# A change to a kernel

A Trainium2 kernel in Tile for eight cores. Each change is traced through the code before it is run; then its result is given, and at the end why.

## The inputs

From the reference program:

~~~python
kernel_name = 'mk_early_fusion_d1_tok_img1024_r4_37cdb2'
~~~

The reference program's inputs, by name, type and shape, before any split over the cores:

~~~text
x: bfloat16 [4, 5, 128, 128]
txt: bfloat16 [4, 512, 256]
L0_tok_W: bfloat16 [320, 256]
L0_tok_gamma: bfloat16 [256]
L0_attn_norm_w: bfloat16 [256]
L0_attn_Wq: bfloat16 [256, 1024]
L0_attn_Wkv: bfloat16 [256, 2048]
L0_attn_Wout: bfloat16 [1024, 256]
L0_attn_Wg: bfloat16 [256, 16]
L0_ffn_gate_w: bfloat16 [256, 8]
L0_ffn_w1: bfloat16 [8, 256, 1024]
L0_ffn_w2: bfloat16 [8, 1024, 256]
~~~

## The kernel

This version passes the check below.

~~~python
from contextlib import ExitStack
import concourse.bass as bass
import concourse.tile as tile
from concourse import mybir
from concourse.libnrt import PhysicalAddress, logical_to_physical_core_id
from concourse.masks import make_identity
from concourse.replica_groups import get_dma_mask_from_physical
BF = mybir.dt.bfloat16
FH = mybir.dt.float16
F32 = mybir.dt.float32
ACTF = mybir.ActivationFunctionType
ALU = mybir.AluOpType
AX = mybir.AxisListType
PSUM = bass.MemoryType.PSUM
ORDERED = {mybir.EngineType.PE, mybir.EngineType.DVE, mybir.EngineType.Activation}
POOL = mybir.EngineType.Pool
SP = mybir.EngineType.SP
P = 128
NT = 6
NCORES = 8
SLOTS = 192
EPS = 1e-5
RMS_EPS = 1.1920928955078125e-07
CHUNKS = ((0, 2), (2, 4), (4, 6))
SHIFT, SAFE_MIN, SAFE_MAX = 18.0, 1e-30, 1e30
SCORE = 100.0
def input_shard_spec():
    b = ("core_a", "core_b")
    return {
        "x": (b, None, None, None),
        "txt": (b, None, None),
        "L0_attn_Wq": (None, "hbm"),
        "L0_attn_Wout": ("hbm", None),
        "L0_attn_Wg": (None, "hbm"),
        "L0_ffn_w1": ("hbm", None, None),
        "L0_ffn_w2": ("hbm", None, None),
    }
def on_act(e, j):
    return j < NT - 1 or e != 2
def in_turn(*steps):
    steps = list(steps)
    while steps:
        for step in list(steps):
            try:
                next(step)
            except StopIteration:
                steps.remove(step)
def rank_of(arm):
    return arm.logical % NCORES
def route(arm, rank):
    logical = arm.logical - arm.logical % NCORES + rank
    phys = logical_to_physical_core_id(logical, arm.node_id_4, trn_type="TRN2")
    pa = PhysicalAddress.from_phys(phys, node_id=arm.node_id_4)
    return pa.pnc, pa.rid, get_dma_mask_from_physical(int(arm) % 128, phys)
def kernel(tc: tile.TileContext, ins: dict, outs: list) -> None:
    with ExitStack() as est:
        Kernel(tc, ins, outs[0], est).run()
class Kernel:
    def __init__(self, tc, ins, out, est):
        self.tc, self.nc, self.ins, self.out, self.est = tc, tc.nc, ins, out, est
        self.cp = est.enter_context(tc.tile_pool(name="const", bufs=1))
        self.wp = est.enter_context(tc.tile_pool(name="work", bufs=3))
        self.groups = [list(range(NCORES))]
    def run(self):
        tc, cp = self.tc, self.cp
        self.recv = cp.tile([P, NT, 256], FH, name="recv")
        self.recv2 = cp.tile([P, NT, 256], FH, name="recv2")
        self.fin = cp.tile([P, 4, NT, 256], BF, name="fin")
        self.flags = cp.tile([P, NCORES, 16], F32, name="flags")
        self.nc.vector.memset(self.recv2[:].rearrange("p j c -> p (j c)").bitcast(F32), 0.0)
        shared = [self.recv[:], self.recv2[:], self.fin[:], self.flags[:]]
        self.true_max = False
        with tc.collective(replica_groups=self.groups, shared_outs=shared, sems=NT + 2 * len(CHUNKS) + 1) as cc:
            self.cc = cc
            self.loads()
            self.consts()
            self.layer()
        unsafe = self.nc.values_load(self.flag[0:1, 0:1], min_val=0, max_val=1)
        with tc.If(unsafe > 0):
            self.again()
    def again(self):
        tc, nc, cp = self.tc, self.nc, self.cp
        self.true_max = True
        self.unlimit = cp.tile([P, 1], F32, name="unlimit")
        nc.vector.reciprocal(out=self.unlimit[:], in_=self.limit[:])
        nc.vector.tensor_scalar(out=self.unlimit[:], in0=self.unlimit[:], scalar1=0.125, scalar2=None, op0=ALU.mult)
        self.headsel = cp.tile([8, 8, P], BF, name="headsel")
        nc.gpsimd.memset(self.headsel[:], 1.0)
        nc.gpsimd.affine_select(
            out=self.headsel[:], in_=self.headsel[:], compare_op=ALU.is_equal, fill=0.0, base=0,
            pattern=[[-1, 8], [0, P]], channel_multiplier=1,
        )
        shared = [self.recv[:], self.recv2[:], self.fin[:]]
        with tc.collective(replica_groups=self.groups, shared_outs=shared, sems=NT + 2 * len(CHUNKS)) as cc:
            self.cc = cc
            self.layer()
    def layer(self):
        tc = self.tc
        with tc.tile_pool(name="ps_a", bufs=4, space=PSUM) as self.sp, tc.tile_pool(
            name="ps_m", bufs=2, space=PSUM
        ) as self.mp, tc.tile_pool(name="ps_g", bufs=2, space=PSUM) as self.gp:
            with tc.tile_pool(name="pt", bufs=22) as self.ptp:
                if not self.true_max:
                    self.alloc()
                with tc.manual_schedule(engines=ORDERED):
                    self.stages()
            with tc.tile_pool(name="ep", bufs=1, reuse_waits="tile") as ep:
                self.moe(ep)
    def stages(self):
        fast = not self.true_max
        groups = [(i, g) for i in range(NT) for g in range(i + 1)]
        slots = [[] for _ in range(len(groups) + 12)]
        for i in range(NT):
            first, last = i * (i + 1) // 2, i * (i + 1) // 2 + i
            for slot, step, args in (
                (first + (i + 2) // 2, self.values, (i, 0)),
                (last + 1, self.values, (i, 1)),
                (last + 3, self.turn_values, (i,)),
                (last + 4, self.project, (i,)),
                (last + 8, self.residual, (i,)),
                (last + 9, self.turn_residual, (i,)),
                (last + 10, self.gate, (i,)),
                (last + 11, self.keys, (i,)),
                (last + 13, self.turn_keys, (i,)),
                (last + 14, self.keep_keys, (i,)),
            ):
                if slot < len(groups) - 2:
                    slots[slot].insert(0 if i == NT - 1 else len(slots[slot]), (step, args))
        self.blk = [{} for _ in range(NT)]
        self.kept = {}
        if fast:
            self.tokens()
        else:
            self.scores(*groups[0])
            self.scores(*groups[1])
        for n in range(len(groups)):
            if n + 2 < len(groups):
                self.scores(*groups[n + 2])
            in_turn(*(step(*args) for step, args in slots[n]))
            if fast and n == 4:
                self.late_consts()
        self.tail()
    def tail(self):
        l = NT - 1
        c = [self.compare(j) for j in range(NT)]
        v, g3, k3, t3 = self.values(l, 1), self.gate(l - 2), self.keys(l - 2), self.turn_keys(l - 2)
        tv, pj = self.turn_values(l, 6), self.project(l)
        r4, tr4, g4 = self.residual(l - 1), self.turn_residual(l - 1, 2), self.gate(l - 1, 4)
        k4, t4 = self.keys(l - 1), self.turn_keys(l - 1, 12)
        r5, tr5, g5, k5, t5 = self.residual(l), self.turn_residual(l), self.gate(l), self.keys(l), self.turn_keys(l, 12)
        n = [self.count(j, 4 if j == l - 1 else 0) for j in range(l)]
        f0, f1 = self.finish(0), self.finish(1)
        x0, x1 = self.gather(0, 6), self.gather(1)
        def go(*steps):
            for step in steps:
                next(step, None)
        hn = [self.normal(j) for j in range(NT)]
        go(c[0], c[0], v, self.keep_keys(l - 3), g3, v, g3, v, g3, v)
        go(c[0], c[0], c[1], c[1])
        go(tv, k3, k3, k3, tv)
        go(c[1], c[1], t3, c[2], pj, self.keep_keys(l - 2), hn[0], c[2], r4, pj)
        go(tr4, r4, tr4, r4, r4, c[2], c[2])
        go(n[0], g4, g4, n[0], n[0], n[0], hn[1])
        go(c[3], g4, n[1], n[1], n[1], n[1], c[3], c[3], c[3], hn[2])
        go(k4, k4, k4, t4, r5, tr5, self.keep_keys(l - 1), r5, tr5, r5, r5, c[4], g5, n[2], g5, n[2], n[2], n[2])
        go(g5, c[4], c[4], hn[3])
        go(k5, k5, k5, t5, c[4], n[3], hn[4], self.keep_keys(l))
        go(c[5], n[3], n[3], n[3], c[5])
        go(hn[5], n[4], n[4], n[4], n[4], f0, f0, f0)
        go(*([f0] * NT), c[5])
        self.last = c[5]
        warm = self.wp.tile([P, 1], F32, name="warm")
        self.nc.scalar.activation(out=warm[:], in_=self.kept["G", l][0][:, 1, 3:4], func=ACTF.Gelu)
        u0 = self.up(0)
        go(x0, f1, x0, f1, f1, f1, f1, f1, x0, *([f1] * NT), u0, u0, c[5], x1, u0, x1, u0, x1)
        in_turn(self.up(1))
        if not self.true_max:
            self.send_check()
    def bank(self, pool, name, spins, dtype=F32):
        ps = pool.tile([P, 512], F32, name=name)
        for _ in range(spins):
            self.nc.tensor.matmul(
                ps[:, 0:256], lhsT=self.ident[:], rhs=self.w16["q"][:, 0, 0:256], start=True, stop=True
            )
        return ps[:].bitcast(dtype)
    def limiter(self):
        nc, cp, wp = self.nc, self.cp, self.wp
        ps = self.mp.tile([P, 2], F32, name="misc")
        nc.tensor.matmul(ps[:], lhsT=self.onesf[:], rhs=self.squares[:], start=True, stop=True)
        tot = wp.tile([P, 2], F32, name="tot")
        nc.vector.tensor_copy(out=tot[:], in_=ps[:])
        prod = wp.tile([P, 1], F32, name="prod")
        nc.vector.tensor_scalar(
            out=prod[:], in0=tot[:, 0:1], scalar1=tot[:, 1:2], scalar2=1e-30, op0=ALU.mult, op1=ALU.add
        )
        nc.gpsimd.tensor_tensor(out=prod[:], in0=prod[:], in1=self.mhalf[:, 0:1], op=ALU.pow)
        self.limit = cp.tile([P, 1], F32, name="limit")
        nc.vector.tensor_scalar(
            out=self.limit[:], in0=prod[:], scalar1=32.0 * SCORE, scalar2=1.0, op0=ALU.mult, op1=ALU.min
        )
    def send_check(self):
        nc, wp, cc = self.nc, self.wp, self.cc
        l = self.lall[:].rearrange("p i h -> p (i h)")
        ok = wp.tile([P, 2, NT * 8], F32, name="ok")
        nc.vector.tensor_scalar(out=ok[:, 0], in0=l, scalar1=1.0 / SAFE_MAX, scalar2=None, op0=ALU.is_ge)
        nc.vector.scalar_tensor_tensor(
            out=ok[:, 1], in0=l, scalar=1.0 / SAFE_MIN, in1=ok[:, 0], op0=ALU.is_le, op1=ALU.mult
        )
        mine = wp.tile([P, 16], F32, name="mine")
        nc.vector.memset(mine[:], 0.0)
        nc.vector.tensor_reduce(out=mine[:, 0:1], in_=ok[:, 1], axis=AX.X, op=ALU.min)
        nc.vector.scalar_tensor_tensor(
            out=mine[:, 0:1], in0=self.limit[:], scalar=1.0, in1=mine[:, 0:1], op0=ALU.is_ge, op1=ALU.mult
        )
        cc.remote_dma_broadcast_einops(
            self.flags[:], mine[:], remote_sem=cc.sems[NT + 2 * len(CHUNKS)], repeat="R p f -> S p R f"
        )
    def read_check(self):
        nc, cp, wp, cc = self.nc, self.cp, self.wp, self.cc
        cc.wait_inc(cc.sems[NT + 2 * len(CHUNKS)], 16, acquire=[self.flags[:]])
        ok = wp.tile([P, 1], BF, name="okall")
        nc.vector.tensor_reduce(out=ok[:], in_=self.flags[:, :, 0], axis=AX.X, op=ALU.min)
        ps = self.gp.tile([1, 1], F32, name="post")
        nc.tensor.matmul(ps[:], lhsT=ok[:], rhs=self.ones[:, 0:1], start=True, stop=True)
        self.flag = cp.tile([1, 1], mybir.dt.int32, name="flag")
        nc.vector.tensor_scalar(out=self.flag[:], in0=ps[:], scalar1=P - 0.5, scalar2=None, op0=ALU.is_lt)
    def minus_max(self, i):
        nc, wp, tok, nb = self.nc, self.wp, slice(i * P, (i + 1) * P), i + 1
        neg = wp.tile([P, 8], BF, name="neg")
        for h in range(8):
            m, r = h // 2, slice(64 * (h % 2), 64 * (h % 2) + 64)
            mx = wp.tile([P, 3], F32, name="rowmax")
            nc.vector.memset(mx[:], -3.0e38)
            for c in range(0, i, 4):
                n = min(4, i - c) * P
                ps = self.sp.tile([P, 512], F32, name="sps")
                nc.tensor.matmul(
                    ps[:, 0:n], lhsT=self.qT[r, m, tok], rhs=self.kT[r, m, c * P : c * P + n], start=True, stop=True
                )
                nc.vector.tensor_reduce(out=mx[:, c // 4 : c // 4 + 1], in_=ps[:, 0:n], axis=AX.X, op=ALU.max)
            ps = self.sp.tile([P, P], F32, name="sps")
            nc.tensor.matmul(ps[:], lhsT=self.qT[r, m, tok], rhs=self.kT[r, m, tok], start=True, stop=True)
            own = wp.tile([P, P], F32, name="diag")
            nc.vector.tensor_copy(out=own[:], in_=ps[:])
            nc.gpsimd.affine_select(
                out=own[:], in_=own[:], compare_op=ALU.is_ge, fill=-3.0e38, base=0, pattern=[[-1, P]],
                channel_multiplier=1,
            )
            nc.vector.tensor_reduce(out=mx[:, 2:3], in_=own[:], axis=AX.X, op=ALU.max)
            nc.vector.tensor_reduce(out=neg[:, h : h + 1], in_=mx[:], axis=AX.X, op=ALU.max, negate=True)
        ps = self.mp.tile([8, P], BF, name="misc")
        nc.tensor.transpose(ps[:], neg[:], self.identb[:])
        rows = wp.tile([8, P], BF, name="negT")
        nc.vector.tensor_copy(out=rows[:], in_=ps[:])
        return rows
    def loads(self):
        nc, ins, cp = self.nc, self.ins, self.cp
        x = ins["x"]
        self.x3 = x3 = cp.tile([40, 2048], BF, name="x3")
        def image(c, eng):
            eng.dma_start(
                out=x3[c * 8 : (c + 1) * 8, :].rearrange("p (i w) -> p i w", i=16),
                in_=x[0, c].rearrange("(i p) w -> p i w", p=8),
            )
        self.txt_sb = cp.tile([P, 4, 256], BF, name="txt_sb")
        nc.gpsimd.dma_start(out=self.txt_sb[:], in_=ins["txt"][0].rearrange("(j p) d -> p j d", p=P))
        self.tokw = cp.tile([40, 8, 256], BF, name="tokw")
        nw = cp.tile([P, 2], BF, name="nw")
        self.gamma = cp.tile([P, 256], BF, name="gamma")
        wq = cp.tile([P, 2, 512], BF, name="wq")
        wk = cp.tile([P, 2, 512], BF, name="wk")
        wv = cp.tile([P, 2, 512], BF, name="wv")
        wg = cp.tile([P, 2, 8], BF, name="wg")
        wkv = ins["L0_attn_Wkv"].rearrange("(k p) d -> p k d", p=P)
        nc.scalar.dma_start(out=self.tokw[:], in_=ins["L0_tok_W"].rearrange("(k q) d -> k q d", q=8))
        for c in range(5):
            image(c, (nc.sync, nc.scalar)[c % 2])
        nc.sync.dma_start(out=nw[:], in_=ins["L0_attn_norm_w"].rearrange("(k p) -> p k", p=P))
        nc.sync.dma_start(out=wq[:], in_=ins["L0_attn_Wq"].rearrange("(k p) d -> p k d", p=P))
        para = nc.scalar.partition_id() % 2
        nc.scalar.dma_start(out=wk[:], in_=wkv[:, :, bass.ds(para * 512, 512)])
        nc.sync.dma_start(
            out=self.gamma[:], in_=ins["L0_tok_gamma"][:].unsqueeze(0).broadcast_to([P, 256])
        )
        nc.scalar.dma_start(out=wv[:], in_=wkv[:, :, bass.ds(para * 512 + 1024, 512)])
        par = nc.sync.partition_id() % 2
        nc.gpsimd.dma_start(out=wg[:], in_=ins["L0_attn_Wg"].rearrange("(k p) d -> p k d", p=P))
        self.warm = cp.tile([P, 1], F32, name="warm0")
        nc.vector.memset(self.warm[:], 0.0)
        self.nw, self.nwf = nw, cp.tile([P, 2], F32, name="nwf")
        self.raw = {"q": wq, "k": wk, "v": wv, "g": wg}
        self.w16 = {n: cp.tile([P, 2, 8 if n == "g" else 512], FH, name="w16" + n) for n in "qkvg"}
        self.squares = cp.tile([P, 2], F32, name="squares")
        self.wo = cp.tile([P, 4, 256], BF, name="wo")
        nc.sync.dma_start(out=self.wo[:], in_=ins["L0_attn_Wout"].rearrange("(k p) d -> p k d", p=P))
        self.gw = cp.tile([P, 2, 8], BF, name="gw")
        gwv = ins["L0_ffn_gate_w"].rearrange("(k p) d -> p k d", p=P)
        nc.sync.dma_start(out=self.gw[:, :, 0:4], in_=gwv[:, :, bass.ds(par * 4, 4)])
        nc.sync.dma_start(out=self.gw[:, :, 4:8], in_=gwv[:, :, bass.ds(4 - par * 4, 4)])
        self.w1 = cp.tile([P, 4, 2, 1024], BF, name="w1")
        self.w2 = cp.tile([P, 4, 8, 256], BF, name="w2")
        for e in range(4):
            nc.sync.dma_start(out=self.w1[:, e], in_=ins["L0_ffn_w1"][e].rearrange("(k p) h -> p k h", p=P))
            nc.sync.dma_start(out=self.w2[:, e], in_=ins["L0_ffn_w2"][e].rearrange("(k p) c -> p k c", p=P))
    def fold(self, name):
        nc = self.nc
        src, dst = self.raw[name], self.w16[name]
        for k in range(2):
            w = self.nwf[:, k : k + 1]
            if name in "qv":
                nc.scalar.activation(out=dst[:, k], in_=src[:, k], func=ACTF.Copy, scale=w)
            else:
                eng = nc.vector if name == "k" else nc.gpsimd
                eng.tensor_scalar(out=dst[:, k], in0=src[:, k], scalar1=w, scalar2=None, op0=ALU.mult)
    def square(self, name):
        sq, n = self.wp.tile([P, 2, 256], FH, name="sq"), "qk".index(name)
        self.nc.scalar.activation(
            out=sq[:], in_=self.w16[name][:, :, ::2], func=ACTF.Square, accum_out=self.squares[:, n : n + 1]
        )
    def consts(self):
        nc, cp = self.nc, self.cp
        self.mhalf = cp.tile([P, 4], F32, name="mhalf")
        nc.gpsimd.memset(self.mhalf[:], -0.5)
        self.onesf = cp.tile([P, P], F32, name="onesf")
        nc.gpsimd.memset(self.onesf[:], 1.0)
        self.ident = cp.tile([P, P], FH, name="ident")
        make_identity(nc, self.ident[:])
        self.vv = cp.tile([P, NT, 8, 65], FH, name="vv")
        nc.gpsimd.memset(self.vv[:, :, :, 64:65], 2.0)
        self.kk = cp.tile([P, NT, 2, 4, 32], FH, name="kk")
        nc.vector.memset(self.kk[:], 1.0)
        nc.gpsimd.memset(self.kk[:, :, 1, :, 2:4], -1.0)
        self.kT2 = cp.tile([P, 2, NT * P], FH, name="kT2")
        tie = cp.tile([P, 2, 4, 32], BF, name="tie")
        nc.gpsimd.memset(tie[:], 2.0**-16)
        pidx = cp.tile([P, 4], F32, name="pidx")
        nc.gpsimd.iota(pidx[:], [[0, 4]], base=0, channel_multiplier=1, allow_small_or_imprecise_dtypes=True)
        for n, sign in ((0, 1.0), (1, -1.0)):
            nc.gpsimd.tensor_scalar(
                out=tie[:, n, :, n], in0=pidx[:], scalar1=sign * 2.0**-16, scalar2=None, op0=ALU.mult
            )
        self.tie = tie
        self.tieT = cp.tile([P, 2, P], BF, name="tieT")
        self.mean256 = cp.tile([P, P], BF, name="mean256")
        nc.gpsimd.memset(self.mean256[:], 1.0 / 256)
        self.identb = cp.tile([P, P], BF, name="identb")
        make_identity(nc, self.identb[:])
        self.iota = cp.tile([P, SLOTS], BF, name="iota")
        nc.gpsimd.iota(
            self.iota[:], [[1, SLOTS]], base=0, channel_multiplier=0, allow_small_or_imprecise_dtypes=True
        )
        self.alpha = cp.tile([P, NT, 4], F32, name="alpha")
        self.beta = cp.tile([P, NT, 4], F32, name="beta")
        nc.gpsimd.memset(self.alpha[:], 0.5)
        for j in range(NT):
            rows = [
                (64.0 * (j + 1) if on_act(e, j) else 0.0) - 1.0
                + sum(64 if on_act(e, k) else 128 for k in range(j + 1, NT))
                for e in range(4)
            ]
            for e in range(4):
                if not on_act(e, j):
                    nc.gpsimd.memset(self.alpha[:, j, e : e + 1], 1.0)
            for v in sorted(set(rows)):
                where = [e for e in range(4) if rows[e] == v]
                step = where[1] - where[0] if len(where) > 1 else 1
                if where == list(range(where[0], where[-1] + 1, step)):
                    nc.gpsimd.memset(self.beta[:, j, where[0] : where[-1] + 1 : step], v)
                else:
                    for e in where:
                        nc.gpsimd.memset(self.beta[:, j, e : e + 1], v)
        self.ones = cp.tile([P, 2], BF, name="ones")
        nc.gpsimd.memset(self.ones[:, 0:1], 1.0)
        nc.gpsimd.memset(self.ones[:, 1:2], 0.5)
    def norm_stats(self, srcs, name, bias, scale):
        nc, wp, n = self.nc, self.wp, len(srcs)
        mv = wp.tile([P, n, 2], F32, name=name + "_mv")
        st = wp.tile([P, n, 6], F32, name=name + "_st")
        for k, src in enumerate(srcs):
            nc.vector.bn_stats(out=st[:, k], in_=src)
        for k in range(n):
            nc.vector.bn_aggr(out=mv[:, k], in_=st[:, k])
        ve = wp.tile([P, n], F32, name=name + "_ve")
        nc.vector.tensor_scalar(out=ve[:], in0=mv[:, :, 1], scalar1=scale, scalar2=bias, op0=ALU.mult, op1=ALU.add)
        rs = wp.tile([P, n], F32, name=name + "_rs")
        nc.gpsimd.tensor_tensor(out=rs[:], in0=ve[:], in1=self.mhalf[:, 0:n], op=ALU.pow)
        return [(mv[:, k, 0:1], rs[:, k : k + 1]) for k in range(n)]
    def mean_var(self, src, name, mv=None):
        nc, wp = self.nc, self.wp
        st = wp.tile([P, 6], F32, name=name + "_st")
        nc.vector.bn_stats(out=st[:], in_=src)
        if mv is None:
            mv = wp.tile([P, 2], F32, name=name + "_mv")[:]
        nc.vector.bn_aggr(out=mv, in_=st[:])
        return mv
    def normalize(self, out, src, mean, rstd):
        self.nc.vector.tensor_scalar(
            out=out, in0=src, scalar1=mean, scalar2=rstd, op0=ALU.subtract, op1=ALU.mult
        )
    def transpose2(self, dst, src, pool, name):
        nc = self.nc
        tp = pool.tile([P, 2, P], FH, name=name)
        for k in range(2):
            nc.tensor.transpose(tp[:, k], src[:, k * P : (k + 1) * P], self.ident[:])
        nc.vector.tensor_copy(out=dst, in_=tp[:])
    def tokens(self):
        nc, cp = self.nc, self.cp
        h0i = cp.tile([P, 2, 256], F32, name="h0i")
        self.h0 = [h0i[:, 0], h0i[:, 1]] + [self.txt_sb[:, j] for j in range(4)]
        x3v = self.x3[:].rearrange("k (n q) -> k n q", q=8)
        hps, T = [], range(2, NT)
        for j in range(2):
            hp = self.sp.tile([P, 256], F32, name="sps")
            for q in range(8):
                nc.tensor.matmul(
                    hp[:], lhsT=x3v[:, j * P : (j + 1) * P, q], rhs=self.tokw[:, q], start=q == 0, stop=q == 7
                )
            hps.append(hp)
        nc.scalar.activation(out=self.warm[:], in_=self.warm[:], func=ACTF.Exp)
        nc.scalar.copy(out=self.nwf[:], in_=self.nw[:])
        stats = self.norm_stats([self.h0[j] for j in T], "ln1", RMS_EPS * EPS, 1.0 + RMS_EPS)
        self.fold("q")
        self.square("q")
        mv0 = self.image_mean(hps[0])
        xn = [self.centred(self.h0[j], *stats[j - 2]) for j in (2, 3)]
        self.fold("k")
        self.square("k")
        self.fold("v")
        self.fold("g")
        st0 = self.image_stats(*mv0)
        self.turn(2, xn[0])
        mv1 = self.image_mean(hps[1])
        self.turn(3, xn[1])
        self.limiter()
        self.qkv(2)
        x0 = self.centred(mv0[1][:], *st0[:2])
        xn += [self.centred(self.h0[j], *stats[j - 2]) for j in (4, 5)]
        self.turn(0, x0)
        st1 = self.image_stats(*mv1)
        self.qkv(3)
        self.turn(4, xn[2])
        self.qkv(0)
        x1 = self.centred(mv1[1][:], *st1[:2])
        self.turn(5, xn[3])
        self.scores(0, 0)
        self.qkv(4)
        self.turn(1, x1)
        self.qkv(5)
        self.qkv(1)
        self.scores(1, 0)
        for j, (mv, st) in enumerate(((mv0, st0), (mv1, st1))):
            nc.gpsimd.tensor_scalar(out=h0i[:, j], in0=mv[1][:], scalar1=st[2], scalar2=None, op0=ALU.mult)
    def late_consts(self):
        nc, cp = self.nc, self.cp
        gps = self.mp.tile([P, 8], F32, name="misc")
        for k in range(2):
            nc.tensor.matmul(gps[:], lhsT=self.mean256[:], rhs=self.gw[:, k], start=k == 0, stop=k == 1)
        self.gwc = cp.tile([P, 2, 8], FH, name="gwc")
        for k in range(2):
            nc.vector.tensor_tensor(out=self.gwc[:, k], in0=self.gw[:, k], in1=gps[:], op=ALU.subtract)
        tp = self.mp.tile([P, 2, P], BF, name="misc")
        for n in range(2):
            nc.tensor.transpose(tp[:, n], self.tie[:, n].rearrange("p e c -> p (e c)"), self.identb[:])
        nc.vector.tensor_copy(out=self.tieT[:], in_=tp[:])
    def image_mean(self, hp):
        nc, wp = self.nc, self.wp
        mv = self.mean_var(hp[:], "tok")
        u = wp.tile([P, 256], F32, name="u")
        nc.vector.scalar_tensor_tensor(
            out=u[:], in0=hp[:], scalar=mv[:, 0:1], in1=self.gamma[:], op0=ALU.subtract, op1=ALU.mult
        )
        ve = wp.tile([P, 2], F32, name="tok_ve")
        nc.vector.tensor_scalar(out=ve[:, 0:1], in0=mv[:, 1:2], scalar1=EPS, scalar2=None, op0=ALU.add)
        t = wp.tile([P, 1], F32, name="tok_t")
        nc.vector.tensor_scalar(
            out=t[:], in0=mv[:, 1:2], scalar1=RMS_EPS * EPS, scalar2=RMS_EPS * EPS * EPS, op0=ALU.mult, op1=ALU.add
        )
        return t, u, ve
    def image_stats(self, t, u, ve):
        nc, wp = self.nc, self.wp
        mu = self.mean_var(u[:], "tokg")
        nc.vector.scalar_tensor_tensor(
            out=ve[:, 1:2], in0=mu[:, 1:2], scalar=1.0 + RMS_EPS, in1=t[:], op0=ALU.mult, op1=ALU.add
        )
        rs = wp.tile([P, 2], F32, name="tok_rs")
        nc.gpsimd.tensor_tensor(out=rs[:], in0=ve[:], in1=self.mhalf[:, 0:2], op=ALU.pow)
        return mu[:, 0:1], rs[:, 1:2], rs[:, 0:1]
    def centred(self, src, mean, rs):
        xn = self.wp.tile([P, 256], FH, name="xn", bufs=4)
        self.normalize(xn[:], src, mean, rs)
        return xn
    def turn(self, j, xn):
        self.transpose2(self.xT[:, :, j * P : (j + 1) * P], xn, self.mp, "misc")
    def alloc(self):
        cp = self.cp
        self.xT = cp.tile([P, 2, NT * P], FH, name="xT")
        self.qT = cp.tile([P, 4, NT * P], FH, name="qT")
        self.kT = cp.tile([P, 4, NT * P], FH, name="kT")
        self.gtanh = cp.tile([P, NT, 8], F32, name="gtanh")
        self.lall = cp.tile([P, NT, 8], F32, name="lall")
        self.own = cp.tile([P, NT, 256], FH, name="own")
        self.hn = cp.tile([P, NT, 256], FH, name="hn")
        self.h1 = cp.tile([P, NT, 256], FH, name="h1")
        self.oh = cp.tile([P, NT, 4, SLOTS], FH, name="oh")
        self.xin = cp.tile([P, 4, 2, SLOTS], FH, name="xin")
        self.hTe = cp.tile([P, 4, 8, SLOTS], FH, name="hTe")
        self.rank = cp.tile([P, 4, NT], F32, name="rank")
    def qkv(self, i):
        nc, tok = self.nc, slice(i * P, (i + 1) * P)
        for name, dst in (("q", self.qT), ("k", self.kT)):
            ps = self.sp.tile([P, 4, P], F32, name="sps")
            w = self.w16[name]
            for m in range(4):
                for k in range(2):
                    nc.tensor.matmul(
                        ps[:, m], lhsT=w[:, k, m * P : (m + 1) * P], rhs=self.xT[:, k, tok], start=k == 0, stop=k == 1
                    )
            if name == "q":
                nc.scalar.mul(out=dst[:, :, tok], in_=ps[:], mul=self.limit[:])
            else:
                nc.vector.tensor_copy(out=dst[:, :, tok], in_=ps[:])
        ps = self.sp.tile([P, 512], F32, name="sps")
        for k in range(2):
            nc.tensor.matmul(ps[:], lhsT=self.xT[:, k, tok], rhs=self.w16["v"][:, k], start=k == 0, stop=k == 1)
        copy = nc.vector.tensor_copy if i < 2 else nc.scalar.copy
        copy(out=self.vv[:, i, :, 0:64], in_=ps[:].rearrange("p (h d) -> p h d", h=8))
        gp = self.mp.tile([P, 8], F32, name="misc")
        for k in range(2):
            nc.tensor.matmul(gp[:], lhsT=self.xT[:, k, tok], rhs=self.w16["g"][:, k], start=k == 0, stop=k == 1)
        nc.scalar.activation(out=self.gtanh[:, i], in_=gp[:], func=ACTF.Tanh, scale=0.5)
    def scores(self, i, g):
        nc, nb = self.nc, i + 1
        if g == 0:
            self.rows = self.minus_max(i) if self.true_max else None
        rows = self.rows
        shift, scale = (0.0, self.unlimit[:]) if self.true_max else (-SHIFT, 0.125)
        sps = [self.sp.tile([P, 4, P], F32, name="sps") for _ in range(2)]
        diag = []
        for s in range(4):
            m, j = divmod(4 * g + s, nb)
            if j == i:
                diag.append(s)
            for hh in range(2):
                r = slice(64 * hh, 64 * hh + 64)
                nc.tensor.matmul(
                    sps[hh][:, s], lhsT=self.kT[r, m, j * P : (j + 1) * P], rhs=self.qT[r, m, i * P : (i + 1) * P],
                    start=True, stop=rows is None,
                )
                if rows is not None:
                    nc.tensor.matmul(
                        sps[hh][:, s], lhsT=self.headsel[:, 2 * m + hh], rhs=rows[:], start=False, stop=True
                    )
        for hh in range(2):
            pt = self.ptp.tile([P, 4, P], BF, name="pt")
            nc.scalar.activation(out=pt[:], in_=sps[hh][:], func=ACTF.Exp, scale=scale, bias=shift)
            if diag:
                step = diag[1] - diag[0] if len(diag) > 1 else 1
                v = pt[:, diag[0] : diag[-1] + 1 : step]
                nc.gpsimd.affine_select(
                    out=v, in_=v, compare_op=ALU.is_ge, fill=0.0, base=0,
                    pattern=[[0, len(diag)], [1, P]], channel_multiplier=-1,
                )
            for s in range(4):
                m, j = divmod(4 * g + s, nb)
                self.blk[i][2 * m + hh, j] = pt[:, s]
    def values(self, i, half):
        nc, wp, blk, b0 = self.nc, self.wp, self.blk[i], 4 * half
        if half == 0:
            self.kept["osb", i] = wp.tile([P, 8, 64], FH, name="osb")
        osb = self.kept["osb", i]
        last = i == NT - 1 and half
        ops = (self.sp if last else self.mp).tile([P, 4, 65], F32, name="sps" if last else "misc")
        for hh in range(4):
            for j in range(i + 1):
                nc.tensor.matmul(
                    ops[:, hh], lhsT=blk[b0 + hh, j], rhs=self.vv[:, j, b0 + hh], start=j == 0, stop=j == i
                )
        yield
        rl = self.lall[:, i, b0 : b0 + 4]
        nc.vector.reciprocal(out=rl, in_=ops[:, :, 64])
        yield
        sc = wp.tile([P, 4], F32, name="sc")
        nc.vector.scalar_tensor_tensor(
            out=sc[:], in0=self.gtanh[:, i, b0 : b0 + 4], scalar=1.0, in1=rl, op0=ALU.add, op1=ALU.mult
        )
        yield
        nc.vector.tensor_tensor(
            out=osb[:, b0 : b0 + 4], in0=ops[:, :, 0:64], in1=sc[:].unsqueeze(2).broadcast_to([P, 4, 64]),
            op=ALU.mult,
        )
    def turn_values(self, i, spins=0):
        nc = self.nc
        tps = self.bank(self.mp, "misc", spins, FH)[:, 0:512].rearrange("p (k q) -> p k q", k=4)
        of = self.kept.pop(("osb", i))[:].rearrange("p h d -> p (h d)")
        for k in range(4):
            nc.tensor.transpose(tps[:, k], of[:, k * P : (k + 1) * P], self.ident[:])
        yield
        oT = self.kept["oT", i] = self.wp.tile([P, 4, P], FH, name="oT")
        nc.vector.tensor_copy(out=oT[:], in_=tps)
    def project(self, i):
        nc, cc, oT = self.nc, self.cc, self.kept.pop(("oT", i))
        wps = self.mp.tile([P, 256], F32, name="misc")
        for k in range(4):
            nc.tensor.matmul(wps[:], lhsT=oT[:, k], rhs=self.wo[:, k], start=k == 0, stop=k == 3)
        yield
        nc.vector.scalar_tensor_tensor(
            out=self.own[:, i], in0=self.h0[i], scalar=0.5, in1=wps[:], op0=ALU.mult, op1=ALU.add
        )
        for arm in self.tc.SwitchCoreId([POOL]):
            pid, rid, mask = route(arm, rank_of(arm) ^ 1)
            cc.remote_dma(
                self.recv[:, i], self.own[:, i], remote_sem=cc.sems[i], pid=pid, routing_id=rid, dma_engine_mask=mask
            )
    def residual(self, i):
        nc, wp, cc = self.nc, self.wp, self.cc
        cc.wait_inc(cc.sems[i], 16, acquire=[self.recv[:, i]])
        h1 = self.h1[:, i]
        nc.vector.tensor_tensor(out=h1, in0=self.own[:, i], in1=self.recv[:, i], op=ALU.add)
        yield
        st = wp.tile([P, 6], F32, name="ln2_st")
        nc.vector.bn_stats(out=st[:], in_=h1)
        yield
        mv = wp.tile([P, 2], F32, name="ln2_mv", bufs=NT)
        nc.vector.bn_aggr(out=mv[:], in_=st[:])
        yield
        ve = wp.tile([P, 1], F32, name="ln2_ve")
        nc.vector.tensor_scalar(out=ve[:], in0=mv[:, 1:2], scalar1=EPS, scalar2=None, op0=ALU.add)
        rs = wp.tile([P, 1], F32, name="ln2_rs", bufs=NT)
        nc.gpsimd.tensor_tensor(out=rs[:], in0=ve[:], in1=self.mhalf[:, 0:1], op=ALU.pow)
        self.kept["ln2", i] = rs[:]
        self.kept["norm", i] = mv[:, 0:1], rs[:]
    def turn_residual(self, i, spins=0):
        nc = self.nc
        tp = self.bank(self.gp, "post", spins, FH)[:, 0:256].rearrange("p (k q) -> p k q", k=2)
        for k in range(2):
            nc.tensor.transpose(tp[:, k], self.h1[:, i, k * P : (k + 1) * P], self.ident[:])
        yield
        hT = self.kept["hT", i] = self.wp.tile([P, 2, P], FH, name="hT")
        nc.vector.tensor_copy(out=hT[:], in_=tp)
    def gate(self, i, spins=0):
        nc, wp = self.nc, self.wp
        hT = self.kept.pop(("hT", i))
        gp = self.bank(self.gp, "post", spins)[:, 0:8]
        for k in range(2):
            nc.tensor.matmul(gp, lhsT=hT[:, k], rhs=self.gwc[:, k], start=k == 0, stop=k == 1)
        yield
        mx = wp.tile([P, 1], F32, name="mx")
        nc.vector.tensor_reduce(out=mx[:], in_=gp, axis=AX.X, op=ALU.max, negate=True)
        yield
        rs = self.kept.pop(("ln2", i))
        nb = wp.tile([P, 1], F32, name="nb")
        nc.vector.tensor_tensor(out=nb[:], in0=mx[:], in1=rs, op=ALU.mult)
        ex = wp.tile([P, 8], F32, name="ex")
        se = wp.tile([P, 1], F32, name="se")
        nc.scalar.activation(out=ex[:], in_=gp, func=ACTF.Exp, scale=rs, bias=nb[:], accum_out=se[:])
        self.kept["ex", i] = ex, se
    def keys(self, i):
        nc, wp = self.nc, self.wp
        ex, se = self.kept.pop(("ex", i))
        rse = wp.tile([P, 1], F32, name="rse")
        nc.vector.reciprocal(out=rse[:], in_=se[:])
        yield
        flat = self.kk[:, i].rearrange("p n e c -> p (n e c)")
        hi, lo = (flat[:, c : c + 252].rearrange("p (n r) -> p n r", n=2)[:, :, 0:97:32] for c in (2, 3))
        full = wp.tile([P, 4], F32, name="full")
        for dst, src in ((hi, ex[:, 0:4].unsqueeze(1).broadcast_to([P, 2, 4])), (full[:], ex[:, 0:4])):
            nc.vector.tensor_scalar(
                out=dst, in0=src, scalar1=rse[:], scalar2=2.0**14, op0=ALU.mult, op1=ALU.mult
            )
        yield
        nc.vector.tensor_tensor(
            out=lo, in0=full[:].unsqueeze(1).broadcast_to([P, 2, 4]), in1=hi, op=ALU.subtract
        )
    def turn_keys(self, i, spins=0):
        nc = self.nc
        tp = self.bank(self.gp, "post", spins, FH)[:, 0:256].rearrange("p (k q) -> p k q", k=2)
        self.kept["keys", i] = tp
        for n in range(2):
            nc.tensor.transpose(tp[:, n], self.kk[:, i, n].rearrange("p e c -> p (e c)"), self.ident[:])
        yield
    def keep_keys(self, i):
        self.nc.vector.tensor_copy(
            out=self.kT2[:, :, i * P : (i + 1) * P], in_=self.kept.pop(("keys", i))
        )
        yield
    def normal(self, i):
        self.normalize(self.hn[:, i], self.h1[:, i], *self.kept.pop(("norm", i)))
        yield
    def gather(self, e, spins=0):
        nc = self.nc
        ps = self.bank(self.gp, "post", spins)[:, 0 : 2 * SLOTS].rearrange("p (k s) -> p k s", k=2)
        for cb in range(2):
            for j in range(NT):
                nc.tensor.matmul(
                    ps[:, cb], lhsT=self.hn[:, j, cb * P : (cb + 1) * P], rhs=self.oh[:, j, e],
                    start=j == 0, stop=j == NT - 1,
                )
            yield
        nc.vector.tensor_copy(out=self.xin[:, e], in_=ps)
    def compare(self, j):
        nc, wp, n = self.nc, self.wp, (j + 1) * P
        pieces = [(c0, min(n, c0 + 512)) for c0 in range(0, n, 512)]
        racc = wp.tile([P, len(pieces), 4], F32, name=f"racc{len(pieces)}")
        G = [wp.tile([P, NT * P], BF, name="G", bufs=8) for _ in range(4)]
        self.kept["G", j] = racc, G
        for e in (0, 1, 3, 2) if j == NT - 1 else range(4):
            for x, (c0, c1) in enumerate(pieces):
                rows, trow = slice(32 * e, 32 * e + 4), slice(32 * e, 32 * e + 2)
                w, last = c1 - c0, c1 == n
                dps = self.sp.tile([P, 512], F32, name="sps")
                nc.tensor.matmul(
                    dps[:, 0:w], lhsT=self.kT2[rows, 0, j * P : (j + 1) * P], rhs=self.kT2[rows, 1, c0:c1],
                    start=True, stop=not last, tile_position=(32 * e, 0),
                )
                if last:
                    nc.tensor.matmul(
                        dps[:, w - P : w], lhsT=self.tieT[trow, 0], rhs=self.tieT[trow, 1], start=False, stop=True,
                        tile_position=(32 * e, 0),
                    )
                acc = racc[:, x, e : e + 1]
                if on_act(e, j):
                    nc.scalar.activation(
                        out=G[e][:, c0:c1], in_=dps[:, 0:w], func=ACTF.Sign, bias=2.0**-60, accum_out=acc
                    )
                else:
                    nc.vector.tensor_scalar(
                        out=G[e][:, c0:c1], in0=dps[:, 0:w], scalar1=0.0, scalar2=0.0, op0=ALU.is_ge, op1=ALU.add,
                        accum_out=acc,
                    )
            yield
    def count(self, j, spins=0):
        nc, wp = self.nc, self.wp
        racc, G = self.kept.pop(("G", j))
        if j:
            cs = self.bank(self.mp, "misc", spins)[:, 0 : 4 * NT].rearrange("p (e i) -> p e i", e=4)
            for e in range(4):
                k = 1 if on_act(e, j) else 0
                for i in range(j):
                    nc.tensor.matmul(
                        cs[:, e, i : i + 1], lhsT=G[e][:, i * P : (i + 1) * P], rhs=self.ones[:, k : k + 1],
                        start=True, stop=True,
                    )
        yield
        row = racc[:, 0]
        if racc.shape[1] == 2:
            nc.vector.tensor_tensor(out=row, in0=row, in1=racc[:, 1], op=ALU.add)
        t2 = wp.tile([P, 4], F32, name="t2")
        nc.vector.tensor_tensor(out=t2[:], in0=row, in1=self.alpha[:, j], op=ALU.mult)
        yield
        nc.vector.tensor_tensor(out=self.rank[:, :, j], in0=t2[:], in1=self.beta[:, j], op=ALU.add)
        yield
        if j:
            r = self.rank[:, :, 0:j]
            nc.vector.tensor_tensor(out=r, in0=r, in1=cs[:, :, 0:j], op=ALU.subtract)
    def finish(self, e):
        nc, j = self.nc, NT - 1
        racc, G = self.kept["G", j]
        act = on_act(e, j)
        cs = self.mp.tile([P, NT], F32, name="misc")
        for i in range(j):
            nc.tensor.matmul(
                cs[:, i : i + 1], lhsT=G[e][:, i * P : (i + 1) * P], rhs=self.ones[:, act : act + 1],
                start=True, stop=True,
            )
        row, rank = racc[:, 0, e : e + 1], self.rank[:, e]
        yield
        nc.vector.tensor_tensor(out=row, in0=row, in1=racc[:, 1, e : e + 1], op=ALU.add)
        yield
        nc.vector.tensor_tensor(out=rank[:, 0:j], in0=rank[:, 0:j], in1=cs[:, 0:j], op=ALU.subtract)
        nc.vector.tensor_scalar(
            out=rank[:, j:NT], in0=row, scalar1=0.5 if act else 1.0, scalar2=(64.0 * NT if act else 0.0) - 1.0,
            op0=ALU.mult, op1=ALU.add,
        )
        yield
        for j in range(NT):
            nc.vector.tensor_scalar(
                out=self.oh[:, j, e], in0=self.iota[:], scalar1=rank[:, j : j + 1], scalar2=None, op0=ALU.is_equal
            )
            yield
    def up(self, e):
        nc = self.nc
        for m in range(0, 8, 2):
            ps = self.sp.tile([P, 2, SLOTS], F32, name="sps")
            for mm in range(2):
                for k in range(2):
                    nc.tensor.matmul(
                        ps[:, mm], lhsT=self.w1[:, e, k, (m + mm) * P : (m + mm + 1) * P], rhs=self.xin[:, e, k],
                        start=k == 0, stop=k == 1,
                    )
            nc.scalar.activation(out=self.hTe[:, e, m : m + 2], in_=ps[:], func=ACTF.Gelu)
            yield
    def moe(self, ep):
        nc, tc, rank = self.nc, self.tc, self.rank
        oh = self.oh
        hT = self.hTe
        ohT = ep.tile([P, 6, NT * P], FH, name="ohT")
        y = ep.tile([P, 6, 256], FH, name="y")
        psl = ep.tile([P, 6], F32, name="psl")
        facc = ep.tile([P, NT, 256], F32, name="facc")
        part = ep.tile([P, NT, 256], FH, name="part")
        res = ep.tile([P, NT, 256], BF, name="res")
        for q in range(2):
            pair = a, b = (2 * q, 2 * q + 1)
            parts = [[(a, 0, 0, P)], [(a, P, 0, 64), (b, 0, 64, 64)], [(b, 64, 0, P)]]
            for e in pair:
                if q == 0:
                    in_turn(self.finish(2 + e))
                else:
                    in_turn(self.gather(e))
            if q:
                for e in pair:
                    in_turn(self.up(e))
            for c, segs in enumerate(parts):
                c += 3 * q
                tp = self.sp.tile([P, NT * P], FH, name="sps")
                src = oh[:].rearrange("p j e s -> p j (e s)")[:, :, c * P : (c + 1) * P]
                for j in range(NT):
                    nc.tensor.transpose(tp[:, j * P : (j + 1) * P], src[:, j], self.ident[:])
                nc.vector.tensor_copy(out=ohT[:, c], in_=tp[:])
                pps = self.gp.tile([P, 1], F32, name="post")
                for e, s0, p0, n in segs:
                    for j in range(NT):
                        nc.tensor.matmul(
                            pps[p0 : p0 + n], lhsT=oh[:, j, e, s0 : s0 + n], rhs=self.kk[:, j, 1, e, 0:1],
                            start=j == 0, stop=j == NT - 1,
                        )
                nc.vector.tensor_scalar(
                    out=psl[:, c : c + 1], in0=pps[:], scalar1=2.0**-14, scalar2=None, op0=ALU.mult
                )
            for c, segs in enumerate(parts):
                c += 3 * q
                ps = self.mp.tile([P, 256], F32, name="misc")
                for k in range(8):
                    for e, s0, p0, n in segs:
                        nc.tensor.matmul(
                            ps[p0 : p0 + n], lhsT=hT[:, e, k, s0 : s0 + n], rhs=self.w2[:, e, k],
                            start=k == 0, stop=k == 7,
                        )
                nc.vector.tensor_scalar(
                    out=y[:, c], in0=ps[:], scalar1=psl[:, c : c + 1], scalar2=None, op0=ALU.mult
                )
            for j in range(NT):
                ps = self.sp.tile([P, 256], F32, name="sps")
                for c in range(3 * q, 3 * q + 3):
                    nc.tensor.matmul(
                        ps[:], lhsT=ohT[:, c, j * P : (j + 1) * P], rhs=y[:, c], start=c == 3 * q,
                        stop=c == 3 * q + 2,
                    )
                if q == 0:
                    nc.vector.scalar_tensor_tensor(
                        out=facc[:, j], in0=self.h1[:, j], scalar=0.5, in1=ps[:], op0=ALU.mult, op1=ALU.add
                    )
                else:
                    nc.vector.tensor_tensor(out=part[:, j], in0=facc[:, j], in1=ps[:], op=ALU.add)
                if not (q or j or self.true_max):
                    self.read_check()
                if q and j + 1 in [c1 for _, c1 in CHUNKS]:
                    self.swap_halves(part, j // 2)
        for c in range(len(CHUNKS)):
            self.to_rank0(part, res, c)
    def swap_halves(self, part, c):
        cc, js = self.cc, slice(*CHUNKS[c])
        for arm in self.tc.SwitchCoreId([POOL]):
            r = rank_of(arm)
            pid, rid, mask = route(arm, r ^ 1)
            theirs = slice(64, 128) if r % 2 == 0 else slice(0, 64)
            cc.remote_dma(
                self.recv2[theirs, js], part[theirs, js], remote_sem=cc.sems[NT + c], pid=pid, routing_id=rid,
                dma_engine_mask=mask,
            )
    def to_rank0(self, part, res, c):
        nc, cc, fin, js = self.nc, self.cc, self.fin, slice(*CHUNKS[c])
        cc.wait_inc(cc.sems[NT + c], 16, acquire=[self.recv2[:, js]])
        nc.vector.tensor_tensor(out=res[:, js], in0=part[:, js], in1=self.recv2[:, js], op=ALU.add)
        sem = cc.sems[NT + len(CHUNKS) + c]
        outv = self.out.rearrange("b (j p) d -> p b j d", p=P)
        for arm in self.tc.SwitchCoreId([POOL, SP]):
            r = rank_of(arm)
            if r != 0:
                pid, rid, mask = route(arm, 0)
                mine = slice(64, 128) if r % 2 else slice(0, 64)
                cc.remote_dma(
                    fin[mine, r // 2, js], res[mine, js], remote_sem=sem, pid=pid, routing_id=rid, dma_engine_mask=mask
                )
            else:
                nc.sync.dma_start(out=outv[0:64, 0, js], in_=res[0:64, js])
                cc.wait_inc(sem, 3 * 16 + 4 * 8, acquire=[fin[:, :, js]])
                nc.sync.dma_start(out=outv[64:128, 0, js], in_=fin[64:128, 0, js])
                for j in range(*CHUNKS[c]):
                    nc.sync.dma_start(out=outv[:, 1:4, j], in_=fin[:, 1:4, j])
~~~

## The check

Each version is built for the chip and then run in the instruction-level simulator with its race detector on. The run must end, and the outputs must be finite and agree with the reference within bounds. A version can fail by a data race, a semaphore race, a deadlock, NaN or inf, wrong values, a read of memory that it has not written, or a refusal by the build. The simulator fills memory that was never written with NaN and refuses most reads of bytes that still belong to an earlier tile. Tile gives a tile its slot at its first write; tiles of one tag take their slots in the order in which the code first writes them, while other ready work may be reordered; a deadlock over slots is found when the kernel is built. The race detector takes semaphore waits and drains, with what follows from them, as order. Queue order serves between TensorE's matmuls and transposes, except in the row-tile case below; on another engine it does not order a compute instruction's write after an earlier compute instruction's read, whatever the distance. It also counts as data races, when nothing orders them, two engines on one PSUM bank and 32-partition quadrant, reads included; two matmuls from different row tiles of one tiling mode into one bank and quadrant; and two Pool instructions in which different Q7 cores both read or both write the same 16 partitions, the cores being counted from each operand's start partition. A wait on an engine's compute instruction covers its earlier compute instructions. Most reads of SBUF or PSUM bytes last written under another tensor's name are refused, padding included.

## Change 1, to the kernel above

~~~diff
--- before.py
+++ after.py
@@ -124,7 +124,7 @@
                 (last + 13, self.turn_keys, (i,)),
                 (last + 14, self.keep_keys, (i,)),
             ):
-                if slot < len(groups) - 2:
+                if slot < len(groups) - 1:
                     slots[slot].insert(0 if i == NT - 1 else len(slots[slot]), (step, args))
         self.blk = [{} for _ in range(NT)]
         self.kept = {}
@@ -143,11 +143,12 @@
     def tail(self):
         l = NT - 1
         c = [self.compare(j) for j in range(NT)]
-        v, g3, k3, t3 = self.values(l, 1), self.gate(l - 2), self.keys(l - 2), self.turn_keys(l - 2)
-        tv, pj = self.turn_values(l, 6), self.project(l)
-        r4, tr4, g4 = self.residual(l - 1), self.turn_residual(l - 1, 2), self.gate(l - 1, 4)
-        k4, t4 = self.keys(l - 1), self.turn_keys(l - 1, 12)
-        r5, tr5, g5, k5, t5 = self.residual(l), self.turn_residual(l), self.gate(l), self.keys(l), self.turn_keys(l, 12)
+        v, k3, t3 = self.values(l, 1), self.keys(l - 2), self.turn_keys(l - 2)
+        tv, pj = self.turn_values(l, 4), self.project(l)
+        r4, tr4, g4 = self.residual(l - 1), self.turn_residual(l - 1, 3), self.gate(l - 1, 3)
+        k4, t4 = self.keys(l - 1), self.turn_keys(l - 1, 9)
+        r5, tr5, g5 = self.residual(l), self.turn_residual(l, 2), self.gate(l, 3)
+        k5, t5 = self.keys(l), self.turn_keys(l, 8)
         n = [self.count(j, 4 if j == l - 1 else 0) for j in range(l)]
         f0, f1 = self.finish(0), self.finish(1)
         x0, x1 = self.gather(0, 6), self.gather(1)
@@ -155,18 +156,12 @@
             for step in steps:
                 next(step, None)
         hn = [self.normal(j) for j in range(NT)]
-        go(c[0], c[0], v, self.keep_keys(l - 3), g3, v, g3, v, g3, v)
-        go(c[0], c[0], c[1], c[1])
-        go(tv, k3, k3, k3, tv)
-        go(c[1], c[1], t3, c[2], pj, self.keep_keys(l - 2), hn[0], c[2], r4, pj)
-        go(tr4, r4, tr4, r4, r4, c[2], c[2])
-        go(n[0], g4, g4, n[0], n[0], n[0], hn[1])
-        go(c[3], g4, n[1], n[1], n[1], n[1], c[3], c[3], c[3], hn[2])
-        go(k4, k4, k4, t4, r5, tr5, self.keep_keys(l - 1), r5, tr5, r5, r5, c[4], g5, n[2], g5, n[2], n[2], n[2])
-        go(g5, c[4], c[4], hn[3])
-        go(k5, k5, k5, t5, c[4], n[3], hn[4], self.keep_keys(l))
-        go(c[5], n[3], n[3], n[3], c[5])
-        go(hn[5], n[4], n[4], n[4], n[4], f0, f0, f0)
+        go(c[0], c[0], k3, k3, k3, v, t3, c[0], c[0], c[1], c[1], v, v, v, self.keep_keys(l - 2), c[1], c[1], tv, tv)
+        go(c[2], c[2], pj, n[0], n[0], n[0], pj, c[2], c[2], r4, tr4, hn[0], r4, tr4, r4, n[0], r4)
+        go(c[3], g4, g4, c[3], n[1], g4, n[1], n[1], c[3], n[1], hn[1], n[2], c[3], k4, k4, k4, t4, n[2], n[2], n[2])
+        go(r5, tr5, self.keep_keys(l - 1), r5, tr5, n[3], c[4], r5, r5, g5, n[3], g5, n[3], hn[2], g5, c[4], n[3], hn[3])
+        go(c[4], c[4], k5, k5, k5, t5, hn[4], self.keep_keys(l))
+        go(c[5], n[4], c[5], hn[5], n[4], n[4], n[4], f0, f0, f0)
         go(*([f0] * NT), c[5])
         self.last = c[5]
         warm = self.wp.tile([P, 1], F32, name="warm")
@@ -569,7 +564,7 @@
             self.kept["osb", i] = wp.tile([P, 8, 64], FH, name="osb")
         osb = self.kept["osb", i]
         last = i == NT - 1 and half
-        ops = (self.sp if last else self.mp).tile([P, 4, 65], F32, name="sps" if last else "misc")
+        ops = (self.gp if last else self.mp).tile([P, 4, 65], F32, name="post" if last else "misc")
         for hh in range(4):
             for j in range(i + 1):
                 nc.tensor.matmul(
~~~

### Trace

1. The hunks in order.
- `stages`: the bound becomes `slot < len(groups) - 1`, touching the slot lists and whatever now falls in slot 19.
- `tail`, first part: `g3` is dropped, and the spin counts of `tv`, `tr4`, `g4`, `t4`, `tr5`, `g5`, `t5` change (tags "misc" and "post").
- `tail`, `go` lines: a new interleaving, touching the order of "post", "misc", "sps", "G", "racc1/2", `kT2`, `rank`, `kept`.
- `values`: the last half goes from `self.sp`/"sps" to `self.gp`/"post", shape [P,4,65] F32.

2. Which steps land in slot 19? `len(groups)` is 21, so the limit goes from 19 to 20. `last` for i=0..5 is 0, 2, 5, 9, 14, 20.
- i=2: last+14 = 19, `keep_keys(2)`. i=3: last+10 = 19, `gate(3)`.
- i=1 ends at 16. i=4 has 13, 15, 17, 18, then 22. i=5 has 15+3 = 18, then 21.

These two are exactly the removed `self.keep_keys(l - 3)` and `g3`. The loop `for n in range(len(groups))` reaches n=19, so each is issued once. `keys(3)` is at 20, not scheduled, and `k3` remains in the tail. No step is duplicated or lost.

3. Are slot 19's inputs present? `turn_keys(2)` is at 18 and sets `kept["keys", 2]`. `turn_residual(3)` at 18 sets `hT`, and `residual(3)` at 17 sets `ln2`. `gwc` comes from `late_consts` at n=4, or from the first layer on the second pass. All are earlier.

In "post" (2 buffers), slot 18 first writes `turn_keys(2)` then `turn_residual(3)`. `gate(3)` can take the latter's bank, freed by its `hT` copy in slot 18, on which `gate(3)`'s first matmul depends anyway; the former's is freed by `keep_keys(2)`, which `in_turn` issues first in slot 19 because i=2 was appended before i=3. This closes.

4. Does each generator run fully, and after its inputs?
- `compare` needs four nexts: c0 and c1 on line 1, c2 on line 2, c3 on line 3, c4 two on line 4 and two on line 5. c5 has two on line 6, one on line 7 and one in the kept `go(x0, ...)` line.
- `v`: one, then three, all before `tv, tv`, which pops `osb`. `pj` follows `tv`.
- `r4` has four nexts on line 2; the first precedes `tr4`, the fourth precedes `g4` (which pops `("ln2", 4)` on its third).
- `r5` has four on line 4 before the first `g5`. `tr5` has two, with its copy before `g5`.
- `k3`, `k4`, `k5` have three each, before `t3`, `t4`, `t5`, and each follows its gate's third next.
- n0 to n4: four each. hn0 to hn5 each once, after their `norm`, before `x0`.

No `kept` key is popped early.

5. Is `kT2` written before each compare reads it? c2 needs tile 2: slot 19. c3 needs tile 3: `self.keep_keys(l - 2)` on line 1. c4 needs tile 4: line 4, before c4's first next. c5 needs tile 5: end of line 5. Yes for all.

6. The new tenant of "post". The first-write order with two banks is: gate3 A, v B, t3 A, tr4 B, g4 A, t4 B, tr5 A, g5 B, t5 A, x0 B, x1 A.
- v in B follows `turn_keys(2)`, whose copy, `keep_keys(2)`, is in slot 19.
- t3 in A follows gate3's max and exp, in slot 19.
- tr4 in B needs v's last read: the fourth `v` is on line 1, tr4 on line 2.
- g4 in A needs `keep_keys(3)`: line 1.
- t4 in B needs tr4's copy: line 2.
- tr5 in A needs g4's exp, g4's third next on line 3.
- g5 in B needs `keep_keys(4)`, earlier on line 4.
- t5 in A needs tr5's copy; x0 in B needs g5's exp; x1 in A needs `keep_keys(5)`.

Every release is issued before the claim. The tile is 4×65×4 = 1040 bytes, inside a 2 KiB bank, and PSUM remains 4+2+2 = 8 banks. Its four head groups run one after another, each opening with `start=j == 0`; the Trainium skill's PSUM page says such a start clears bits and not data, so finished heads remain intact.

7. "misc": tv A, pj B, n1 A, n2 B, n3 A, n4 B, f0 A, f1 B. n1's fourth next precedes n2; n2 ends line 3 before n3; n3 ends on line 4, n4 before f0. `count(0)` takes no bank. No early claim.

8. "G" has 8 buffers, four per compare. c2 reuses c0's, which have no reader, since `if j:` skips count(0). c3 reuses c1's, read by n1's matmuls, yet line 3 is `go(c[3], g4, g4, c[3], n[1], ...`: two c3 passes come before n1. Is that a slot deadlock?

The ACT write of c3 e0 waits for n1's PE matmuls. On PE the work between is c3 e0's matmuls, g4's spins and matmuls, and c3 e1's matmuls. Their "sps" banks were freed by c2's ACT reads, ahead of the blocked write. g4 needs `hT` from DVE and bank A from `keep_keys(3)`, both independent of c3's ACT write. n1 needs c1's G, already written. g4's exp on ACT comes after n1 in code. PE and DVE therefore advance, n1 releases G, and ACT proceeds: no cycle.

c4 reuses c2's after n2's matmuls on line 3; c5 reuses c3's after n3's on line 4.

9. "racc1" has three buffers for c0 to c3. c3 takes c0's, last read by n0's second next (`t2`) on line 2. "racc2" serves only c4 and c5. This closes.

10. `rank` order: `r = self.rank[:, :, 0:j]` in count(j) needs earlier columns. n0's third is on line 2, n1's on line 3 before n2's fourth, n3's on line 4, n4's on line 6, then `f0`. The first f0 follows two c5 passes, so G for e=0 exists; f1 needs e=1, the second pass. `warm` reads racc column 3, written by c5's third pass (e=3) on line 7.

11. Row tiles and bank sharing. Compare matmuls at `tile_position=(32 * e, 0)` reuse an sps bank only after the ACT or DVE read of its former tile, so a wait separates different row tiles. Removing v from "sps" only shifts rotation. The spins write columns 0:256 fp32 with full 128-row operands, and later transposes or matmuls overwrite on the same engine. Every spun tile is read only where it was rewritten.

12. Cross-core waits: r4 waits for project(4), sent in slot 18; r5 on line 4 waits for the partner's second `pj`, on line 2. No core waits before its own send. Send order and semaphore counts are unchanged.

13. Weighing: the riskiest access is c3's two G writes ahead of n1. It closes because PE reaches `lhsT=G[e][:, i * P : (i + 1) * P]` without any ACT result issued after them. The next is v in "post", closed by its fourth next preceding tr4. No fault was found, so the forecast is a pass.

Verdict before the run: it passes the check (chance of passing: 88 in 100).

### Result

The version passed the check.

## Why change 1 passed

A near version produced NaN or inf:

~~~text
concourse.bass_interp.WorkerFailure: Worker process crashed during simulation: 3 (exit code 1), 4 (exit code 1)
Worker 3 raised bass_rust.NonfiniteError: post_4481 has 32768 nan elements, 100%
(The other workers' errors are in this exception's `raised`, and on stderr.)
~~~

From that version to this one:

~~~diff
--- before.py
+++ after.py
@@ -158,5 +158,5 @@
         hn = [self.normal(j) for j in range(NT)]
         go(c[0], c[0], k3, k3, k3, v, t3, c[0], c[0], c[1], c[1], v, v, v, self.keep_keys(l - 2), c[1], c[1], tv, tv)
-        go(c[2], c[2], pj, n[0], n[0], n[0], pj, c[2], c[2], tr4, r4, hn[0], r4, tr4, r4, n[0], r4)
+        go(c[2], c[2], pj, n[0], n[0], n[0], pj, c[2], c[2], r4, tr4, hn[0], r4, tr4, r4, n[0], r4)
         go(c[3], g4, g4, c[3], n[1], g4, n[1], n[1], c[3], n[1], hn[1], n[2], c[3], k4, k4, k4, t4, n[2], n[2], n[2])
         go(r5, tr5, self.keep_keys(l - 1), r5, tr5, n[3], c[4], r5, r5, g5, n[3], g5, n[3], hn[2], g5, c[4], n[3], hn[3])
~~~

The easiest place to break is the order of `r4` and `tr4` in the second new `go` line. The first `next` of `residual(4)` runs `nc.vector.tensor_tensor(out=h1, in0=self.own[:, i], in1=self.recv[:, i], op=ALU.add)`, the only write of `self.h1[:, 4]`. The first `next` of `turn_residual(4, 3)` transposes that slice. `c[2], c[2], r4, tr4, hn[0]` issues the write first, so Tile sees a read after a write and makes PE wait.

The near version has `tr4, r4` there. Its transposes read `h1[:, 4]` before any write of it, so no producer can be waited for; the later add merely becomes a write after a read. Unwritten memory holds NaN. The message fits: `post_4481` is a "post" tile, and 32768 elements at 100% is 128 × 2 × 128, the two transposed halves that `hT` copies. The message names no instruction, but of the two steps that the swap moves only `tr4` reads a "post" tile, in its second `next`.

The deciding rule is Tile's: dependencies follow the order in which the code issues the instructions, here the order in which the generators are stepped. The kernel before this change was safe because `r4` stood near the end of the line before `go(tr4, r4, tr4, r4, r4, c[2], c[2])`. The fallback layer with the near order was not run.

On a chip. No chip run of this version is shown, and a pass in the simulator leaves that open.

The trace in hindsight. The forecast was right. Step 4 decided it: "`r4` has four nexts on line 2; the first precedes `tr4`", which is the order whose reversal gave NaN, although step 13 ranked the "G" reuse as riskier. The recounts agree: four nexts for each of `r4`, `r5` and `n[0]` to `n[4]`, slot 19 holding `keep_keys(2)` and `gate(3)`, and 1040 bytes for `ops`. The pass settles for this build the doubts of steps 6 and 8: `v` in "post", and two `c[3]` passes ahead of the first `n[1]`, form no slot cycle.

To carry over. When hand-stepped generators are re-interleaved, check for each buffer they share, here `h1`, that the step writing it is issued before the first step reading it, because a read issued first has no write to wait for.
